# A change to a kernel

A Trainium2 kernel in raw Bass. Each change is traced through the code before it is run; then its result is given, and at the end why.

## The inputs

From the reference program:

~~~python
kernel_name = 'mk_gnn_preln_d4_gnn_r32_810ac8'
~~~

The reference program's inputs, by name, type and shape:

~~~text
x: float32 [3125, 64]
src: int32 [103125]
dst: int32 [103125]
edge_attr_64: float32 [103125, 64]
edge_attr_8: float32 [103125, 8]
edge_weight: float32 [103125]
L0_gnn_W: float32 [64, 64]
L0_gnn_a: float32 [1, 128]
L0_gnn_ln_gamma: float32 [64]
L0_gnn_ln_beta: float32 [64]
L1_gnn_Wk1: float32 [64, 64]
L1_gnn_Wk2: float32 [64, 64]
L1_gnn_Wk3: float32 [64, 576]
L1_gnn_Wv1: float32 [64, 64]
L1_gnn_Wv2: float32 [64, 64]
L1_gnn_Wv3: float32 [64, 576]
L1_gnn_W_logit: float32 [128, 4]
L1_gnn_W_out: float32 [576, 64]
L2_gnn_W: float32 [64, 64]
L2_gnn_a_src: float32 [64]
L2_gnn_a_dst: float32 [64]
L2_gnn_b: float32 [64]
L3_gnn_attn_w: float32 [128]
~~~

## The kernel

This version passes the check below. Parts that the changes do not touch are left out, as marked.

~~~python
from contextlib import ExitStack, contextmanager
import concourse.bass as bass
from concourse import mybir
P = 128
N, D, E = 3125, 64, 103125
NB = -(-N // P)
NP = NB * P
W = 808
K = 4
T = W // K
TW = K * P
S = 8
# ... lines 13 to 46 left out
class Steps:
    def __init__(self, eng, sem):
        self.eng, self.sem, self.n, self.var = eng, sem, 0, None
    def ran(self, ins):
        ins.then_inc(self.sem, 1)
        self.n += 1
    def settle(self):
        if self.var is None:
            if self.n:
                self.eng.wait_ge(self.sem, self.n)
        else:
            self.eng.wait_ge(self.sem, self.var + self.n)
    def do(self, ins):
        self.ran(ins)
        self.settle()
    @contextmanager
    def loop(self, trips, steps):
        n = self.n
        with self.eng.Fori(0, trips) as i:
            self.var = i * steps
            yield i
            assert self.n - n == steps, (self.n - n, steps)
        self.var, self.n = None, n + trips * steps
def build(nc, x_in, src_in, dst_in, dst_before, dst_after, ea64, ea8, ew, w0, a0, gam, bet, wk1, wk2, wk3, wv1, wv2, wv3,
# ... lines 71 to 88 left out
    with ExitStack() as ctx:
        def sb(name, shape, dt=F32):
            return ctx.enter_context(nc.sbuf_tensor(name, shape, dt))
        def sem(name):
            return ctx.enter_context(nc.semaphore(name))
# ... lines 94 to 114 left out
        proj = sb("proj", [P, NB, D + 3])
        feat, score_of, other_of = proj[:, :, 2:D + 2], proj[:, :, 0], proj[:, :, 1]
# ... lines 117 to 128 left out
        lowest = sb("lowest", [P, 1])
# ... lines 130 to 143 left out
        ptile = [cv(N) for _ in range(2)]
# ... lines 145 to 188 left out
        ctile4 = [*ctile, m_row[:, 0:N], spare]
        unused = big_m.bitcast(BF16)[:, 0:N]
        stile4 = [*stile, spare, m_row[:, 0:N]]
        mask4 = [*mask, *(v.bitcast(BF16)[:, 0:N] for v in ptile)]
        ot = arena[0:D + 1, NP + 2 * N:NP + 2 * N + NP]
        mx = [sb(f"mx{i}", [P, 4]) for i in range(4)]
        slope_score = sb("slope_score", [P, NB])
        lw = [sb(f"lw{i}", [P, D]) for i in range(2)]
# ... lines 197 to 253 left out
        table = sb("table", [P, 2])
        carryc = sb("carryc", [P, D])
        banks = ctx.enter_context(nc.psum_tensor("banks", [P, 8 * COLS], F32))
        ps = [banks[:, i * COLS:(i + 1) * COLS] for i in range(8)]
        phase = sem("phase")
        pe_go, pool_go, dve_go = sem("pe_go"), sem("pool_go"), sem("dve_go")
        dve_steps = sem("dve_steps")
        loaded, wloaded, consts = sem("loaded"), sem("wloaded"), sem("consts")
        setup_d, setup_p, setup_a = sem("setup_d"), sem("setup_p"), sem("setup_a")
        walk_in, key_ps, key_sb = sem("walk_in"), sem("key_ps"), sem("key_sb")
        hot_ready = sem("hot_ready")
        counted_ps, summed = sem("counted_ps"), sem("summed")
        apart_sb, left_ready, left_go = sem("apart_sb"), sem("left_ready"), sem("left_go")
        flushed = [sem(f"flushed{i}") for i in range(2)]
        win_in = [sem(f"win_in{i}") for i in range(2)]
        relaid_sb = sem("relaid_sb")
        relaid_out = [sem(f"relaid_out{i}") for i in range(4)]
        placed_zeroed, placed_out, seed_in = sem("placed_zeroed"), sem("placed_out"), sem("seed_in")
        counted, shifted = sem("counted"), sem("shifted")
        first_in = [sem(f"first_in{i}") for i in range(2)]
        row_found = [sem(f"row_found{i}") for i in range(NF)]
        row_counted = sem("row_counted")
        rows_ready = sem("rows_ready")
        ln_var, ln_std, h_ready = sem("ln_var"), sem("ln_std"), sem("h_ready")
        ht_ps, ht_sb = sem("ht_ps"), sem("ht_sb")
        proj_ps, proj_sb, brow_ps, brow_sb = sem("proj_ps"), sem("proj_sb"), sem("brow_ps"), sem("brow_sb")
        c_in = [sem(f"c_in{i}") for i in range(2)]
        c4_in = [sem(f"c4_in{i}") for i in range(4)]
        mask_in = [sem(f"mask_in{i}") for i in range(4)]
        mask_out = [sem(f"mask_out{i}") for i in range(2)]
        row_maxed, bias_ready, scored = sem("row_maxed"), sem("bias_ready"), sem("scored")
        sp_go = sem("sp_go")
        masked, maxed = sem("masked"), sem("maxed")
        arg_ready, exp_ready, p_ready, pv_done = (
            sem("arg_ready"), sem("exp_ready"), sem("p_ready"), sem("pv_done"))
        mt_ps, mt_sb, stat_sb, mrow_ps, mrow_sb = (
            sem("mt_ps"), sem("mt_sb"), sem("stat_sb"), sem("mrow_ps"), sem("mrow_sb"))
        ot_sb, agg_ps = sem("ot_sb"), sem("agg_ps")
        act_q, act_a, act_r = sem("act_q"), sem("act_a"), sem("act_r")
        table_out = sem("table_out")
        ea_in = [sem(f"ea_in{i}") for i in range(2)]
        gathered = [sem(f"gathered{i}") for i in range(2)]
        xs_out = [sem(f"xs_out{i}") for i in range(2)]
        hs_out = [sem(f"hs_out{i}") for i in range(2)]
        u_ready, ut_ps, ut_sb = sem("u_ready"), sem("ut_ps"), sem("ut_sb")
        sht_in = [sem(f"sht_in{i}") for i in range(2)]
        h1_ps, h1_sb, h2_ps, h2k_sb, h2v_sb = (
            sem("h1_ps"), sem("h1_sb"), sem("h2_ps"), sem("h2k_sb"), sem("h2v_sb"))
        tb_ps, bt_sb, half_k, yk_ps, prod_sb, lg_ps, lg_sb = (
            sem("tb_ps"), sem("bt_sb"), sem("half_k"), sem("yk_ps"), sem("prod_sb"), sem("lg_ps"), sem("lg_sb"))
        fold_ps, fold_sb = sem("fold_ps"), sem("fold_sb")
        chain_d, chain_p = sem("chain_d"), sem("chain_p")
        split_in, ot_clear, weights_in = sem("split_in"), sem("ot_clear"), sem("weights_in")
        split_sb, split_out = sem("split_sb"), [sem(f"split_out{i}") for i in range(2)]
        raw_in = [sem(f"raw_in{i}") for i in range(2)]
        tile_in = [sem(f"tile_in{i}") for i in range(2)]
        hidden_in = [sem(f"hidden_in{i}") for i in range(2)]
        xa_sb, xa_ps, xat_sb = sem("xa_sb"), sem("xa_ps"), sem("xat_sb")
        tv_ps, y_ps, dt_sb, vt_sb, msg_ps, msg_sb, msgx_ps, run_sb = (
# ... lines 313 to 319 stand in the diff
        x_ready, x_out = sem("x_ready"), sem("x_out")
        def barrier(eng, k):
            eng.drain().then_inc(phase, 1)
            eng.wait_ge(phase, 5 * k)
        def at(sem_, value, eng):
            if not (isinstance(value, int) and value <= 0):
                eng.wait_ge(sem_, value)
        def fence(eng, go):
            eng.sem_inc(go, 1)
        def panel(g):
            lo = g * WIDE
            n = WIDE if g < PANELS - 1 else WN - lo
            return lo, n, (GN - 1 + lo + n - 1) // 4
        def copied_after(g, i):
            return 4 * (59 + 4 * g) + 1 + 2 * i
        def stored_after(g, i):
            return 4 * (60 + 4 * g + i)
        block = ctx.enter_context(nc.Block())
        def each(first, last, body):
            for b in range(first, last):
                body(b, b % 4, b // 4, b // 2)
        @block.sync
        def _(sp):
            sp.dma_start(walkc, const[:, C_ALL:C_END]).then_inc(walk_in, 16)
            for tile, rows in ((dgi, dst_in), (sgi, src_in)):
                rows = rows.rearrange("p w -> (p w)").rearrange("(g n) -> g n", n=GE)
                sp.dma_start(tile[:, 0, :], rows[0:P, :]).then_inc(walk_in, 16)
                sp.dma_start(tile[0:G1, 1, :], rows[P:GN, :]).then_inc(walk_in, 16)
            rows = dst_before.rearrange("p w -> (p w)").rearrange("(g n) -> g n", n=GE)
            with nc.allow_non_contiguous_dma(reason="one number of each group"):
                sp.dma_start(last_dst[:, 0:1], rows[0:P, 0:1]).then_inc(walk_in, 16)
                sp.dma_start(last_dst[0:G1, 1:2], rows[P:GN, 0:1]).then_inc(walk_in, 16)
            sp.dma_start(cst[:, :], const[:, 0:C_ALL]).then_inc(consts, 16)
            sp.dma_start(srci[:, :], src_in).then_inc(loaded, 16)
            sp.dma_start(dsti[:, :], dst_in).then_inc(loaded, 16)
            sp.dma_start(dprev, dst_before).then_inc(loaded, 16)
            sp.dma_start(dnext, dst_after).then_inc(loaded, 16)
            sp.wait_ge(setup_d, 1)
            sp.dma_start(x[:, 0:NB - 1, :], x_in[0:(NB - 1) * P, :].rearrange("(b p) f -> p b f", p=P)).then_inc(loaded, 16)
            sp.dma_start(x[0:N - (NB - 1) * P, NB - 1, :], x_in[(NB - 1) * P:N, :]).then_inc(loaded, 16)
            sp.dma_start(wtmp[:, 0, :], w0).then_inc(wloaded, 16)
            sp.dma_start(wtmp[:, 1, :], w2).then_inc(wloaded, 16)
            with nc.allow_non_contiguous_dma(reason="columns of 64 numbers"):
                for k in range(2):
                    sp.dma_start(vtmp[:, 0, k:k + 1], a0[0, k * D:(k + 1) * D].rearrange("(d o) -> d o", o=1)).then_inc(wloaded, 16)
                sp.dma_start(vtmp[:, 1, 0:1], a2s.rearrange("(d o) -> d o", o=1)).then_inc(wloaded, 16)
                sp.dma_start(vtmp[:, 1, 1:2], a2d.rearrange("(d o) -> d o", o=1)).then_inc(wloaded, 16)
                for k in range(2):
                    sp.dma_start(main[:, 2, k:k + 1], aw3[k * D:(k + 1) * D].rearrange("(d o) -> d o", o=1)).then_inc(wloaded, 16)
            for dest, row in ((gamb, gam), (betb, bet), (b2b, b2)):
                sp.dma_start(dest[:, :], row.rearrange("(o d) -> o d", o=1).to_broadcast([P, D])).then_inc(wloaded, 16)
            sp.wait_ge(setup_d, 2)
            sp.dma_start(h_table[NP:HROWS, :], zeros[:, 0:D]).then_inc(table_out, 16)
            sp.dma_start(carry_rows.rearrange("(p b) f -> p (b f)", p=P), zeros[:, 0:HROWS // P * D]).then_inc(carry_zeroed, 16)
            def flush(q, par):
                sp.wait_ge(summed, q * 4 + 4)
                if not isinstance(q, int):
                    fence(sp, sp_go)
                sp.dma_start(slots_v[q], fbuf[par]).then_inc(flushed[par], 16)
            def store_panel(g, i):
                lo, n, _ = panel(g)
                cols = min(n * WD, N - lo * WD)
                b, nb = QUARTERS[i]
                sp.wait_ge(relaid_sb, 4 * g + i + 1)
                sp.dma_start(c_cols[:, b:b + nb, lo * WD:lo * WD + cols],
                             relaid[i][:, 0:nb * n * WD].rearrange("p (b f) -> p b f", b=nb)[:, :, 0:cols]).then_inc(relaid_out[i], 16)
            for i in range(SL // 8):
                for par in range(2):
                    flush(i * 2 + par, par)
                lo = i * CROW
                if lo < W * D:
                    n = min(CROW, W * D - lo)
                    sp.dma_start(placed_v[:, lo:lo + n], zeros[:, 0:n]).then_inc(placed_zeroed, 16)
            for g in range(PANELS):
                for i in range(4):
                    if stored_after(g, i) >= SL:
                        store_panel(g, i)
            for i in range(4):
                sp.wait_ge(relaid_out[i], 16 * PANELS)
            def load4(b, r):
                sp.dma_start(ctile4[r % 4], c_rows[b]).then_inc(c4_in[r % 4], 16)
            sp.wait_ge(placed_zeroed, 16 * -(-W * D // CROW))
            sp.wait_ge(table_out, 16)
            sp.wait_ge(carry_zeroed, 16)
            for b in range(4):
                load4(b, b)
            barrier(sp, 1)
            def load_pass(rows, tiles, arrived, used, base):
                n = len(tiles)
                def one(b, r, quarter=None, half=None):
                    if not (isinstance(b, int) and b < n):
                        sp.wait_ge(used, b + (base + 1 - n))
                        if not isinstance(b, int):
                            fence(sp, sp_go)
                    sp.dma_start(tiles[r % n], rows[bass.ds(b, 1), :, :].rearrange("o p f -> (o p) f")).then_inc(arrived[r % n], 16)
                for b in range(n):
                    one(b, b)
                each(n, NB, one)
            def store_mask(b, r):
                sp.wait_ge(masked, b + 1)
                if not isinstance(b, int):
                    fence(sp, sp_go)
# ... lines 422 to 428 stand in the diff
            for b in range(2):
                store_mask(b, b)
            each(2, NB - 2, turn4)
            for b in range(NB - 2, NB):
                store_mask(b, b % 4)
            for par in range(2):
                sp.wait_ge(mask_out[par], 16 * (13 - par))
            def load_components(c):
                sp.dma_start(raw[c % 2], ea8[c]).then_inc(raw_in[c % 2], 16)
            def store_components(c):
                sp.wait_ge(split_sb, c + 1)
                for v in range(2):
                    for k in range(3):
                        sp.dma_start(sh_rows[v, c, k * S:(k + 1) * S, :].rearrange("s (g n) -> (s g) n", g=CT),
                                     parts[v][k][c % 2]).then_inc(split_out[c % 2], 16)
            def components_stored(c):
                sp.wait_ge(split_out[c % 2], 16 * 6 * (c // 2 + 1))
            sp.wait_ge(p_ready, NB)
            sp.wait_ge(agg_ps, 4)
            load_components(0)
            load_components(1)
            sp.dma_start(wedge, ew).then_inc(split_in, 16)
            sp.wait_ge(setup_p, 1)
            for k in range(2):
                r = slice(k * D, (k + 1) * D)
                sp.dma_start(w1[r, 0:D], wk1).then_inc(wloaded, 16)
                sp.dma_start(w1[r, D:P], wv1).then_inc(wloaded, 16)
                sp.dma_start(wb[0:D, r], wk2).then_inc(wloaded, 16)
                sp.dma_start(wk3n[r, :], wk3).then_inc(wloaded, 16)
                sp.dma_start(wv3n[r, :], wv3).then_inc(wloaded, 16)
                sp.dma_start(wl[r, 0, 0, 4 * k:4 * k + 4], wlog[D:2 * D, :]).then_inc(wloaded, 16)
                sp.dma_start(wl[r, 0, 1, 4 * k:4 * k + 4], wlog[0:D, :]).then_inc(wloaded, 16)
            sp.dma_start(wb[D:P, 0:D], wv2).then_inc(wloaded, 16)
            for k in range(2):
                sp.dma_start(wo[4 + k][k * D:(k + 1) * D, :], wout[0:D, :]).then_inc(wloaded, 16)
            wout_v = wout[D:D * 9, :].rearrange("(d s) o -> s d o", s=S)
            for s_ in range(S):
                half = s_ % 2
                sp.dma_start(wo[s_ // 2][half * D:(half + 1) * D, :], wout_v[s_]).then_inc(wloaded, 16)
            def p1_load(t, par):
                sp.dma_start(eat[par], ea64[bass.ds(t, 1), :, :].rearrange("o p f -> (o p) f")).then_inc(ea_in[par], 16)
            def p1_first(t, par):
                sp.dma_start(first[par], placed_v[:, bass.ds(t * (K * D), K * D)]).then_inc(first_in[par], 16)
            def p1_components(t, par):
                for k in range(2):
                    sp.dma_start(sht[par][D * k:D * k + 3 * S, :], sh_rows[0, t // CT, :, t % CT * TW:(t % CT + 1) * TW]).then_inc(sht_in[par], 16)
            def p1_rows(t, par, n):
                sp.wait_ge(gathered[par], n)
                sp.dma_start(xs_dump[:, bass.ds(t * (K * D), K * D)], xs[par]).then_inc(xs_out[par], 16)
            def p1_value(t, par):
                sp.wait_ge(h2v_sb, t + 1)
                sp.dma_start(hs_dump[bass.ds(t, 1), :, :].rearrange("o d n -> (o d) n"), h2v[par][0:D, :]).then_inc(hs_out[par], 16)
            full = K * 16
            def p1_turn(t, par, n, more=True):
                p1_rows(t, par, n)
                if more:
                    sp.wait_ge(u_ready, t + 1)
                    p1_first(t + 2, par)
# ... lines 487 to 529 left out
            for par in range(2):
                p2_rows(par, par)
                p2_hidden(par, par)
            barrier(sp, 3)
            for t in range(T):
                if t + 2 < T:
                    sp.wait_ge(xa_sb, t + 1)
                    p2_rows(t + 2, t % 2)
                if t > 1:
                    sp.wait_ge(y_ps, t * 5 - 5)
                    p2_hidden(t, t % 2)
                if t > 3:
                    p2_store(t - 4, t % 2)
            for t in range(T - 4, T):
                p2_store(t, t % 2)
            for par in range(2):
                sp.wait_ge(run_out[par], 16 * (T // 2))
            barrier(sp, 4)
            sp.wait_ge(carry_out, 16)
            sp.dma_start(agg[:, :, 0:D], carry_rows[0:NP, :].rearrange("(b p) f -> p b f", p=P)).then_inc(carries_in, 16)
            barrier(sp, 5)
            for k, layer in enumerate((2, 3)):
                if k:
                    sp.wait_ge(pv_done, PV * 2)
                load_pass(mask_rows, mask4, mask_in, maxed, NB * k)
                load_pass(c_rows, ctile, c_in, p_ready, NB * (1 + k))
            barrier(sp, 6)
            sp.wait_ge(x_ready, 1)
            sp.dma_start(out[0:(NB - 1) * P, :].rearrange("(b p) f -> p b f", p=P), x[:, 0:NB - 1, :]).then_inc(x_out, 16)
            sp.dma_start(out[(NB - 1) * P:N, :], x[0:N - (NB - 1) * P, NB - 1, :]).then_inc(x_out, 16)
            sp.wait_ge(x_out, 32)
        @block.gpsimd
        def _(pool):
            def landed(q):
                pool.wait_ge(flushed[0], 16 * (q // 2 + 1))
                pool.wait_ge(flushed[1], 16 * ((q + 1) // 2))
            def gather_panel(g):
                lo, n, _ = panel(g)
                if g >= 2:
                    pool.wait_ge(relaid_sb, 4 * g - 4)
                for w in range(lo, lo + n):
                    q = min(max((GN - 1 + lo + n - 1) // 4, 53 + 4 * g + (w - lo) // 3), SL // 4 - 1)
                    if (w - lo) % 3 == 0:
                        landed(q)
                    pool.indirect_dma_start(out=win[g % 2][:, (w - lo) * BW:(w - lo + 1) * BW], out_offset=None, in_=slots[0:(q + 1) * 4 * P, :],
                                            in_offset=bass.IndirectOffsetOnAxis(ap=slot_i[:, w:w + 1], axis=0)).then_inc(win_in[g % 2], 16)
            def find_rows(lo, hi):
                for b in range(lo, hi):
                    if b >= NF:
                        pool.wait_ge(row_counted, b - NF + 1)
                    pool.indirect_dma_start(out=found[b % NF], out_offset=None, in_=dst_in,
                                            in_offset=bass.IndirectOffsetOnAxis(ap=row_i[:, b:b + 1], axis=0)).then_inc(row_found[b % NF], 16)
            pool.wait_ge(rows_ready, 1)
            find_rows(0, NB)
            pool.wait_ge(row_counted, NB)
            for g in range(PANELS):
                gather_panel(g)
            pool.wait_ge(placed_zeroed, 16 * -(-W * D // CROW))
# ... lines 588 to 593 stand in the diff
                z = pool.memset(v, 0.0)
            z.then_inc(setup_p, 1)
            for b in range(NB):
                if b in (0, HALVES[1][0]):
                    pool.wait_ge(h_ready, 3 if b == 0 else 4)
                pool.indirect_dma_start(out=placed, out_offset=bass.IndirectOffsetOnAxis(ap=start_i[:, b:b + 1], axis=0),
                                        in_=h[:, b, :], in_offset=None).then_inc(placed_out, 16)
            pool.wait_ge(table_out, 32)
            pool.indirect_dma_start(out=seed[:, :], out_offset=None, in_=h_table,
                                    in_offset=bass.IndirectOffsetOnAxis(ap=dsti[:, 0:1], axis=0)).then_inc(seed_in, 16)
            def p1_gather(t, par, n):
                if n is not None:
                    pool.wait_ge(xs_out[par], n * 16)
                    pool.wait_ge(u_ready, t - 1)
                if not isinstance(t, int):
                    fence(pool, pool_go)
                for k in range(K):
                    if k == 1:
                        at(bt_sb, t * 2 - 5, pool)
                    elif k == 2:
                        at(prod_sb, t - 3, pool)
                    elif k == 3:
                        at(bt_sb, t * 2 - 4, pool)
                    pool.indirect_dma_start(out=xs[par][:, k * D:(k + 1) * D], out_offset=None, in_=h_table,
                                            in_offset=bass.IndirectOffsetOnAxis(ap=srci[:, t * K + k:t * K + k + 1], axis=0)).then_inc(gathered[par], 16)
            pool.wait_ge(loaded, 16 * 6)
            p1_gather(0, 0, None)
            p1_gather(1, 1, None)
            for t in range(2, T):
                p1_gather(t, t % 2, t // 2)
            barrier(pool, 2)
# ... lines 625 to 631 stand in the diff
                pool.wait_ge(msgr_sb, t + 1)
                at(run_sb, t, pool)
                at(run_out[par], t // 2 * 16, pool)
                for c in range(K):
                    before = run[par][:, (c - 1) * D:c * D] if c else run[1 - par][:, (K - 1) * D:K * D]
                    summing.do(pool.tensor_tensor(carried, before, same_prev[:, t * K + c:t * K + c + 1].to_broadcast([P, D]), ALU.mult))
                    step = pool.tensor_tensor(run[par][:, c * D:(c + 1) * D], carried, msgr[:, c * D:(c + 1) * D], ALU.add)
                    if c < K - 1:
                        summing.do(step)
                    else:
                        step.then_inc(run_sb, 1)
            def p2_xa(t, par):
                pool.wait_ge(tile_in[par], (t // 2 + 1) * 16)
                at(xa_ps, t - 1, pool)
                ac = logit.rearrange("p h c -> p c h")[:, t * K:(t + 1) * K, :]
                o = xa[par].rearrange("p (c f) -> p c f", c=K)
                i0 = xs2[par].rearrange("p (c f) -> p c f", c=K)
                for hd, (lo, hi) in enumerate(HEADS):
                    pool.tensor_tensor(o[:, :, lo:hi], i0[:, :, lo:hi], ac[:, :, hd:hd + 1].to_broadcast([P, K, hi - lo]), ALU.mult)
                pool.tensor_tensor(x0[par].rearrange("p (c f) -> p c f", c=K), i0, ac[:, :, 0:1].to_broadcast([P, K, D]), ALU.mult).then_inc(xa_sb, 1)
            for t in range(T + 4):
                if t < T:
                    p2_xa(t, t % 2)
                if t > 3:
                    p2_run(t - 4, t % 2)
            barrier(pool, 4)
            for b in range(NB):
                if b == 9:
                    pool.wait_ge(chain_d, 9)
                    pool.indirect_dma_start(out=carry_rows, out_offset=bass.IndirectOffsetOnAxis(ap=carry_i[:, 0:1], axis=0),
                                            in_=carryc[:, :], in_offset=None).then_inc(carry_out, 16)
                pool.indirect_dma_start(out=got[:, b, :], out_offset=None, in_=run_rows,
                                        in_offset=bass.IndirectOffsetOnAxis(ap=end_i[:, b:b + 1], axis=0)).then_inc(sums_in[b >= HALVES[1][0]], 16)
            barrier(pool, 5)
            barrier(pool, 6)
        @block.tensor
        def _(pe):
            pe.wait_ge(setup_d, 3)
            def over_groups(dest, left, right):
                for h, n in enumerate((P, G1)):
                    last = pe.matmul(dest, left(h, n), right[h][0:n, :], start=h == 0, stop=h == 1)
                return last
            def select(bank, of, k):
                over_groups(ps[bank][:, 0:SL], lambda h, n: of[0:n, h, k * P:(k + 1) * P], chosen).then_inc(key_ps, 1)
            over_groups(ps[7][:, 0:SL], lambda h, n: minus[0:n, :], passed)
            over_groups(ps[6][:, 0:WN], lambda h, n: ones[0:n, :], ended).then_inc(key_ps, 1)
            for k in range(KE):
                select(k, dgf, k)
            for k in range(KE):
                if k == 2:
                    pe.wait_ge(key_sb, 2)
                select(4 + k, keyf, k)
            for k in range(KE):
                pe.wait_ge(key_sb, 3 + k)
                select(k, lowf, k)
            def step(s, r):
                pe.wait_ge(hot_ready, s + 1)
                pe.wait_ge(left_ready, s + 1)
                at(summed, s - 1, pe)
                if not isinstance(s, int):
                    fence(pe, pe_go)
# ... lines 693 to 736 left out
            def sums(base, rows):
                def body(b, par, i):
                    pe.wait_ge(p_ready, b + (base + 1))
                    if not isinstance(b, int):
                        fence(pe, pe_go)
                    for j in range(NJ):
                        n = min(COLS, N - j * COLS)
                        last = pe.matmul(ps[j][0:rows, 0:n], proj[:, b, 2:rows + 2] if base else lw[par][:, :], ptile[par][:, j * COLS:j * COLS + n],
# ... lines 745 to 888 left out
            def p2_back(t):
                pe.wait_ge(msg_sb, t + 1)
                at(msgr_sb, t, pe)
# ... lines 892 to 926 left out
            for k, layer in enumerate((2, 3)):
# ... lines 928 to 934 left out
                for i in range(2):
                    pe.wait_ge(stat_sb, 2 * k + i + 1)
                    for b in range(NB):
# ... lines 938 to 940 left out
                        last = pe.transpose(ps[bank % 8][:, (b % 4) * P:(b % 4 + 1) * P], stat[:, 2 + i, b:b + 1].to_broadcast([P, P]), ident)
# ... lines 942 to 948 left out
        def _(act):
# ... lines 950 to 1006 left out
            def l0_mask(b, r, quarter, half):
                act.wait_ge(c4_in[r], quarter * 16 + 16)
                if not (isinstance(b, int) and b < 2):
                    act.wait_ge(row_maxed, b - 1)
                    act.wait_ge(mask_out[r % 2], half * 16)
                act.activation(mask[r % 2], ctile4[r], ACT.Relu, bias=big[:, :], scale=-BIG).then_inc(masked, 1)
            def l0_score(b, r):
                act.wait_ge(bias_ready, b + 1)
                at(exp_ready, b - 1, act)
                act.activation(stile[r % 2], brow[:, 0:N], ACT.Identity, bias=mx[r][:, 0:1], scale=0.2).then_inc(scored, 1)
            def l0_exp(b, r):
                act.wait_ge(arg_ready, b + 1)
                at(pv_done, b - 1, act)
                act.activation(ptile[r % 2], stile[r % 2], ACT.Exp).then_inc(exp_ready, 1)
# ... lines 1021 to 1105 left out
            def p2_back(t):
                act.wait_ge(msgx_ps, t + 1)
                at(run_sb, t, act)
                act.activation(msgr, ps[7][:, 0:TW // 2], ACT.Copy).then_inc(msgr_sb, 1)
# ... lines 1110 to 1119 left out
            for k, layer in enumerate((2, 3)):
# ... lines 1121 to 1128 left out
                def score(b, r):
                    act.activation(stile4[r], big_m[:, 0:N], ACT.Identity,
                                   bias=proj[:, b, 0:1]).then_inc(scored, 1)
                def exp(b, r):
                    act.wait_ge(arg_ready, b + (NB * (1 + k) + 1))
                    at(pv_done, b + (PV * (1 + k) - 1), act)
                    act.activation(ptile[r % 2], stile4[r], ACT.Exp).then_inc(exp_ready, 1)
# ... lines 1136 to 1156 left out
        def _(dve):
            st = Steps(dve, dve_steps)
            do, ran, settle = st.do, st.ran, st.settle
# ... lines 1160 to 1175 left out
            settle()
# ... lines 1177 to 1182 left out
            settle()
# ... lines 1184 to 1186 left out
            settle()
            for h_, r in halves:
                ran(V.scalar_tensor_tensor(chosen[h_][r, :], iota20[r, 0:SL], limit_before[r, h_:h_ + 1], passed[h_][r, :], ALU.is_gt, ALU.subtract))
# ... lines 1190 to 1192 left out
            ran(V.memset(proj[:, :, D + 2:D + 3], 1.0))
            dve.wait_ge(consts, 16)
            ran(V.tensor_copy(out=sel[:, :, :], in_=cst[:, C_SEL:C_SEL + 4 * P].rearrange("p (j m) -> p j m", j=4)))
            settle()
# ... lines 1197 to 1205 left out
            for k in range(KE):
                dve.wait_ge(key_ps, 2 + k)
                V.tensor_tensor(offset[:, k, :], ps[k][:, 0:SL], base20, ALU.subtract).then_inc(key_sb, 1)
            dve.wait_ge(loaded, 16 * 6)
            ran(V.tensor_tensor(same_prev[:, :], dsti[:, :], dprev, ALU.is_equal))
            ran(V.tensor_tensor(same_next[:, :], dsti[:, :], dnext, ALU.is_equal))
            ran(V.tensor_copy(out=firstc[:, 0:1], in_=dsti[:, 0:1]))
            for k in range(KE):
                dve.wait_ge(key_ps, 6 + k)
                ran(V.tensor_tensor(col_key[:, k, :], ps[4 + k][:, 0:SL], base20, ALU.subtract))
            ran(V.memset(keep[:, 0:1], 0.0))
            ran(V.tensor_tensor(keep[:, 1:SL], base20[:, 1:SL], base20[:, 0:SL - 1], ALU.is_equal))
# ... lines 1218 to 1224 left out
            settle()
            signal(left_go)
            def hot(s, r):
                at(counted_ps, s - 3, dve)
                for k in range(KE):
                    made = V.tensor_scalar(col_hot[r][:, k * BW:(k + 1) * BW], iota16[:, 0:BW], col_key[:, k, bass.ds(s, 1)], None, ALU.is_equal)
                made.then_inc(hot_ready, 1)
            def total(s, j, n):
# ... lines 1233 to 1236 left out
                if isinstance(s, int) and s == 0:
# ... lines 1238 to 1253 left out
            def row_search(s):
                if s == 14:
                    V.tensor_scalar(diag0, ident, firstc[:, 0:1], None, ALU.mult).then_inc(setup_d, 1)
                if s == 24:
                    dve.wait_ge(setup_a, 1)
                    do(V.tensor_copy(out=frow, in_=ps[0][:, 0:P]))
                    do(V.tensor_tensor(c3_, frow.rearrange("p (o n) -> p o n", o=1).to_broadcast([P, NB, P]),
                                       nid.rearrange("p (b o) -> p b o", o=1).to_broadcast([P, NB, P]), ALU.is_le))
# ... lines 1262 to 1265 left out
                if 48 <= s < 48 + 4 * NB and s % 4 == 0:
# ... lines 1267 to 1269 left out
                    V.scalar_tensor_tensor(junk_b, found[b % NF], nid[:, b:b + 1], ones[:, 0:1].to_broadcast([P, W]),
                                           ALU.is_le, ALU.mult, accum_out=cnt_in[:, b:b + 1]).then_inc(row_counted, 1)
                if s == 150:
# ... lines 1273 to 1276 left out
                    settle()
                    V.tensor_copy(out=upto[:, 1:2], in_=cnt[:, 0:1]).then_inc(counted, 1)
                if s == 160:
                    dve.wait_ge(shifted, 1)
                    do(V.tensor_tensor(exist[:, :], cnt, ps[3][:, 0:NB], ALU.subtract))
# ... lines 1282 to 1301 left out
                        copy_panel(*copies[i * 8 + 8 + j])
            for s in range(SL - 8, SL):
                if s + 2 < SL:
                    hot(s + 2, (s + 2) % 4)
                total(s, s % 8, 16 * (SL // 8 - 1))
                if s in copies:
                    copy_panel(*copies[s])
            for i in range(4):
                copy_panel(INSIDE, i)
            ran(V.tensor_reduce(out=nfull[:, 0:1], in_=same_prev[:, :], op=ALU.min, axis=AX))
            ran(V.tensor_reduce(out=nfull[:, 1:2], in_=same_next[:, :], op=ALU.min, axis=AX))
            for i in range(4):
                copy_panel(INSIDE + 1, i)
            dve.wait_ge(setup_a, 2)
            ran(V.tensor_copy(out=main[:, 0, 2:D + 2], in_=ps[1][0:D, 0:D]))
            ran(V.tensor_copy(out=wtmp[:, 2, :], in_=ps[2][0:D, 0:D]))
            ran(V.tensor_copy(out=main[:, 1, 2:D + 2], in_=wtmp[:, 1, :]))
            ran(V.tensor_copy(out=main[:, 2, 2:D + 2], in_=ident[0:D, 0:D]))
            signal(setup_d)
            dve.wait_ge(setup_a, 3)
            ran(V.tensor_copy(out=main[:, 0, 0:2], in_=ps[3][0:D, 0:2]))
            ran(V.tensor_copy(out=main[:, 1, 0:2], in_=ps[4][0:D, 0:2]))
            settle()
            ran(V.tensor_scalar(vrep[:, :], ones[0:D, :], main[:, 0, 1:2], None, ALU.mult))
            signal(setup_d)
            def bc(v):
                return v.rearrange("p (b o) -> p b o", o=1).to_broadcast([P, v.shape[1], D])
            def norm(src, dest, n, part, relu=0):
                r = slice(*HALVES[part])
                do(V.tensor_reduce(out=stat[:, 0, r], in_=src[:, r, :], op=ALU.add, axis=AX))
                do(V.tensor_scalar(stat[:, 1, r], stat[:, 0, r], 1.0 / D, None, ALU.mult))
                do(V.tensor_tensor(dest[:, r, :], src[:, r, :], bc(stat[:, 1, r]), ALU.subtract))
                do(V.tensor_tensor(tmp_n[:, r, :], dest[:, r, :], dest[:, r, :], ALU.mult))
                V.tensor_reduce(out=stat[:, 2, r], in_=tmp_n[:, r, :], op=ALU.add, axis=AX).then_inc(ln_var, 1)
                dve.wait_ge(ln_std, n)
                do(V.reciprocal(out=stat[:, 0, r], in_=stat[:, 3, r]))
                do(V.tensor_tensor(dest[:, r, :], dest[:, r, :], bc(stat[:, 0, r]), ALU.mult))
                if relu:
                    V.tensor_scalar(dest[:, r, :], dest[:, r, :], 0.0, None, ALU.max).then_inc(h_ready, 1)
                    dve.wait_ge(h_ready, relu)
            def projections(k):
                for g in range(4):
                    n = min(7, NB - 7 * g)
                    dve.wait_ge(proj_ps, 4 * k + g + 1)
                    V.tensor_copy(out=proj[:, 7 * g:7 * g + n, 0:D + 2], in_=ps[g][:, 0:n * (D + 2)].rearrange("p (b f) -> p b f", b=n)).then_inc(proj_sb, 1)
                dve.wait_ge(proj_sb, 4 * (k + 1))
            for i in range(4):
                copy_panel(INSIDE + 2, i)
            for part in range(2):
                norm(x, h, 1 + part, part, 1 + part)
            for i in range(4):
                copy_panel(INSIDE + 3, i)
            projections(0)
            for i in range(4):
                copy_panel(INSIDE + 4, i)
            dve.wait_ge(brow_sb, NJ)
            do(V.tensor_scalar(firstc[:, 1:2], nid[:, 0:1], float(NP), firstc[:, 0:1], ALU.add, ALU.subtract))
            do(V.scalar_tensor_tensor(firstc[:, 1:2], firstc[:, 1:2], nfull[:, 1:2], firstc[:, 0:1], ALU.mult, ALU.add))
# ... lines 1360 to 1379 stand in the diff
            def l0_back(b, r):
# ... lines 1381 to 1391 stand in the diff
            do(V.tensor_reduce(out=lowest[:, :], in_=brow[:, 0:N], op=ALU.min, axis=AX))
            l0_top(0, 0)
            l0_top(1, 1)
            l0_mid(0, 0)
            l0_turn(0, 0, 0, 0)
            l0_turn(1, 1, 0, 0)
            each(2, NB - 2, l0_turn)
            l0_mid(NB - 1, (NB - 1) % 4)
            l0_back(NB - 2, (NB - 2) % 4)
            l0_back(NB - 1, (NB - 1) % 4)
            def collect(k, rows, part):
                for g in (0, 1) if part == 0 else (2, 3):
                    n = min(7, NB - 7 * g)
                    dve.wait_ge(agg_ps, 4 * k + g + 1)
                    ran(V.tensor_copy(out=agg[:, 7 * g:7 * g + n, 0:rows], in_=ps[g][:, 0:n * rows].rearrange("p (b f) -> p b f", b=n)))
                settle()
            def row_bc(v):
                return v.rearrange("p (o f) -> p o f", o=1)
            def clear_tail(k):
                dve.wait_ge(pv_done, PV * (k + 1))
                V.memset(ot[:, N:NP], 0.0).then_inc(ot_clear, 1)
            clear_tail(0)
            for part in range(2):
                r = slice(*HALVES[part])
                row = [P, r.stop - r.start, D]
                collect(0, D, part)
                do(V.tensor_tensor(h[:, r, :], agg[:, r, 0:D], feat[:, r, :], ALU.add))
                norm(h, h, 3 + 2 * part, part)
                do(V.tensor_tensor(h[:, r, :], h[:, r, :], row_bc(gamb[:, :]).to_broadcast(row), ALU.mult))
                do(V.tensor_tensor(h[:, r, :], h[:, r, :], row_bc(betb[:, :]).to_broadcast(row), ALU.add))
                do(V.tensor_tensor(x[:, r, :], x[:, r, :], h[:, r, :], ALU.add))
                norm(x, h, 4 + 2 * part, part, 3 + part)
            def split_step(c, i):
                r = c % 2
                if i == 0:
                    dve.wait_ge(raw_in[r], 16 * (c // 2 + 1))
                    at(split_out[r], 16 * 6 * (c // 2), dve)
                    ran(V.tensor_tensor(square[r], raw[r], raw[r], ALU.mult))
                    return
                v = (square if i < 5 else raw)[r]
                high, mid, low = (p[r] for p in parts[0 if i < 5 else 1])
                settle()
                if i % 4 == 1:
                    ran(V.tensor_copy(out=high, in_=v))
                elif i % 4 == 2:
                    ran(V.tensor_tensor(v, v, high, ALU.subtract))
                elif i % 4 == 3:
                    ran(V.tensor_copy(out=mid, in_=v))
                elif i == 4:
                    ran(V.tensor_tensor(low, v, mid, ALU.subtract))
                else:
                    V.tensor_tensor(low, v, mid, ALU.subtract).then_inc(split_sb, 1)
            for i in range(9):
                split_step(0, i)
            exchange = [0]
            def flipped():
                exchange[0] += 1
                signal(chain_d)
# ... lines 1450 to 1457 left out
            settle()
# ... lines 1459 to 1474 left out
            def fill(t, par, c):
                if c == 0:
                    before, keep = (seed[:, :], None) if isinstance(t, int) and t == 0 else (xd[1 - par][:, (K - 1) * D:K * D], 0)
# ... lines 1478 to 1487 left out
            def times(t, i):
# ... lines 1489 to 1491 left out
                V.tensor_tensor(bt_pair[i].rearrange("p (j n) -> p j n", j=2), banks[:, 5 * COLS:7 * COLS].rearrange("p (j n) -> p j n", j=2),
                                h2k[t % 2].rearrange("p (o n) -> p o n", o=1).to_broadcast([P, 2, TW]), ALU.mult).then_inc(bt_sb, 1)
            def product(t, par):
# ... lines 1495 to 1500 left out
                V.tensor_tensor(prod[par].rearrange("p (o n) -> p o n", o=2), ps[7].rearrange("p (o n) -> p o n", o=2),
                                ut[par].rearrange("p (o n) -> p o n", o=1).to_broadcast([P, 2, TW // 2]), ALU.mult).then_inc(prod_sb, 1)
            def p1(t):
# ... lines 1504 to 1511 left out
                if front:
                    settle()
# ... lines 1514 to 1516 left out
                if front:
                    settle()
# ... lines 1519 to 1530 left out
            def carries(chain_f, chain_b, first, op0, op1):
# ... lines 1532 to 1534 left out
                settle()
# ... lines 1536 to 1551 left out
            settle()
# ... lines 1553 to 1556 left out
            for hd in range(4):
                after(n + hd + 1)
                V.tensor_tensor(logit[:, hd, :], logit[:, hd, :], fwd[:, hd, :], ALU.subtract).then_inc(act_q, 1)
# ... lines 1560 to 1570 left out
            settle()
# ... lines 1572 to 1575 left out
            for hd in range(4):
                after(n + hd + 1)
                ran(V.scalar_tensor_tensor(bwd[:, hd, :], fwd[:, hd, :], 0.0, fwd[:, hd, :], ALU.is_equal, ALU.add))
            n = st.n - 4
            for hd in range(4):
                after(n + hd + 1)
                do(V.reciprocal(out=bwd[:, hd, :], in_=bwd[:, hd, :]))
# ... lines 1583 to 1625 left out
            for k, layer in enumerate((2, 3)):
# ... lines 1627 to 1629 left out
                def largest(b, r, quarter, half):
                    dve.wait_ge(mask_in[r], quarter * 16 + (16 + (7 if r == 0 else 6) * 16 * k))
                    at(maxed, b + NB * k, dve)
                    if b == 0:
                        V.tensor_scalar(big_m[:, 0:N], mask4[r], proj[:, b, 0:1], -1.0, ALU.subtract, ALU.mult).then_inc(maxed, 1)
                    else:
                        V.scalar_tensor_tensor(big_m[:, 0:N], mask4[r], proj[:, b, 0:1], big_m[:, 0:N], ALU.subtract, ALU.max,
                                               reverse0=True).then_inc(maxed, 1)
                each(0, NB, largest)
                settle()
# ... lines 1640 to 1647 left out
                V.tensor_tensor(stat[:, 2, :], other_of, stat[:, 1, :], ALU.subtract).then_inc(stat_sb, 1)
                V.scalar_tensor_tensor(stat[:, 3, :], other_of, slope, stat[:, 1, :], ALU.mult, ALU.subtract).then_inc(stat_sb, 1)
# ... lines 1650 to 1654 left out
                settle()
# ... lines 1656 to 1658 left out
                def rear(b, r, half):
# ... lines 1660 to 1663 left out
                    V.scalar_tensor_tensor(ptile[par], ptile[par], 1.0, ctile[par], ALU.min, ALU.mult).then_inc(p_ready, 1)
# ... lines 1665 to 1673 left out
                for part in range(2):
# ... lines 1675 to 1677 left out
                    do(V.reciprocal(out=stat[:, 1, r], in_=stat[:, 0, r]))
                    do(V.tensor_tensor(agg[:, r, 0:D], agg[:, r, 0:D], bc(stat[:, 1, r]), ALU.mult))
                    if layer == 2:
                        do(V.tensor_tensor(agg[:, r, 0:D], agg[:, r, 0:D], row_bc(b2b[:, :]).to_broadcast([P, r.stop - r.start, D]), ALU.add))
# ... lines 1682 to 1751 left out
~~~

## The check

Each version is built for the chip and then run in the instruction-level simulator with its race detector on. The run must end, and the outputs must be finite and agree with the reference within bounds. A version can fail by a data race, a semaphore race, a deadlock, NaN or inf, wrong values, a read of memory that it has not written, or a refusal by the build. The simulator fills memory that was never written with NaN and refuses most reads of bytes that still belong to an earlier tile.

## Change 1, to the kernel above

~~~diff
--- before.py
+++ after.py
@@ -313,7 +313,7 @@
             sem("tv_ps"), sem("y_ps"), sem("dt_sb"), sem("vt_sb"), sem("msg_ps"), sem("msg_sb"),
             sem("msgx_ps"), sem("run_sb"))
         half_ps = sem("half_ps")
-        msgr_sb, pool_steps = sem("msgr_sb"), sem("pool_steps")
+        msgr_sb, pool_steps, weighed = sem("msgr_sb"), sem("pool_steps"), sem("weighed")
         run_out = [sem(f"run_out{i}") for i in range(2)]
         carry_zeroed, carries_in = sem("carry_zeroed"), sem("carries_in")
         carry_out, sums_in = sem("carry_out"), [sem(f"sums_in{i}") for i in range(2)]
@@ -422,7 +422,7 @@
                 sp.dma_start(mask_rows[bass.ds(b, 1), :, :].rearrange("o p f -> (o p) f"), mask[r % 2]).then_inc(mask_out[r % 2], 16)
             def turn4(b, r, quarter, half):
                 store_mask(b, r)
-                sp.wait_ge(p_ready, b - 1)
+                sp.wait_ge(weighed, b - 1)
                 if not isinstance(b, int):
                     fence(sp, sp_go)
                 load4(b + 2, r + 2)
@@ -588,6 +588,25 @@
             pool.wait_ge(carry_zeroed, 16)
             pool.wait_ge(table_out, 16)
             barrier(pool, 1)
+            summing = Steps(pool, pool_steps)
+            def l0_bias(b):
+                sc, m = proj[:, b, 0:1], mx[b % 4]
+                pool.wait_ge(row_maxed, b + 1)
+                summing.do(pool.tensor_scalar(m[:, 1:2], m[:, 0:1], lowest[:, :], sc, ALU.max, ALU.add))
+                summing.do(pool.tensor_scalar(m[:, 2:3], m[:, 1:2], 0.2, m[:, 1:2], ALU.mult, ALU.max))
+                summing.do(pool.tensor_scalar(m[:, 1:2], m[:, 2:3], -1.0, sc, ALU.mult, ALU.add))
+                summing.do(pool.tensor_scalar(m[:, 0:1], sc, 0.2, None, ALU.mult))
+                pool.tensor_tensor(m[:, 0:1], m[:, 0:1], m[:, 2:3], ALU.subtract).then_inc(bias_ready, 1)
+            def l0_weight(b):
+                m = mx[b % 4]
+                pool.wait_ge(weighed, b + 1)
+                pool.tensor_scalar(lw[b % 2][:, 0:D], feat[:, b, :], m[:, 2:3], None, ALU.mult).then_inc(p_ready, 1)
+            l0_bias(0)
+            l0_bias(1)
+            for b in range(NB):
+                if b + 2 < NB:
+                    l0_bias(b + 2)
+                l0_weight(b)
             pool.wait_ge(p_ready, NB)
             pool.wait_ge(agg_ps, 4)
             for v in (wb, wl, k3[4], wo[4], wo[5], sht[0], sht[1]):
@@ -625,7 +644,6 @@
             for v in sht2:
                 z = pool.memset(v, 0.0)
             z.then_inc(setup_p, 1)
-            summing = Steps(pool, pool_steps)
             summing.do(pool.memset(run[1], 0.0))
             barrier(pool, 3)
             def p2_run(t, par):
@@ -1360,20 +1378,13 @@
             do(V.tensor_copy(out=carry_i[:, :], in_=firstc[:, 1:2]))
             barrier(dve, 1)
             def l0_top(b, r, between=None):
-                sc = proj[:, b, 0:1]
                 dve.wait_ge(masked, b + 1)
-                if not isinstance(b, int):
-                    fence(dve, dve_go)
                 m = mx[r]
                 V.tensor_tensor_reduce(out=unused, in0=brow[:, 0:N], in1=mask[r % 2], scale=1.0, scalar=-3.0e38,
                                        op0=ALU.subtract, op1=ALU.max, accum_out=m[:, 0:1]).then_inc(row_maxed, 1)
                 if between:
                     between()
                 dve.wait_ge(row_maxed, b + 1)
-                do(V.tensor_scalar(m[:, 1:2], m[:, 0:1], lowest[:, :], sc, ALU.max, ALU.add))
-                do(V.scalar_tensor_tensor(m[:, 2:3], m[:, 1:2], 0.2, m[:, 1:2], ALU.mult, ALU.max))
-                ran(V.tensor_scalar(m[:, 1:2], m[:, 2:3], -1.0, sc, ALU.mult, ALU.add))
-                V.scalar_tensor_tensor(m[:, 0:1], sc, 0.2, m[:, 2:3], ALU.mult, ALU.subtract).then_inc(bias_ready, 1)
             def l0_mid(b, r):
                 dve.wait_ge(scored, b + 1)
                 V.scalar_tensor_tensor(stile[r % 2], brow[:, 0:N], mx[r][:, 1:2], stile[r % 2], ALU.add, ALU.max).then_inc(arg_ready, 1)
@@ -1381,11 +1392,9 @@
                 at(pv_done, b - 1, dve)
                 dve.wait_ge(exp_ready, b + 1)
                 m, par = mx[r], r % 2
-                ran(V.scalar_tensor_tensor(ptile[par], ptile[par], 1.0, ctile4[r], ALU.min, ALU.mult, accum_out=m[:, 3:4]))
-                settle()
+                do(V.scalar_tensor_tensor(ptile[par], ptile[par], 1.0, ctile4[r], ALU.min, ALU.mult, accum_out=m[:, 3:4]))
                 do(V.tensor_scalar(m[:, 2:3], m[:, 3:4], 0.0, m[:, 3:4], ALU.is_equal, ALU.add))
-                do(V.reciprocal(out=m[:, 2:3], in_=m[:, 2:3]))
-                V.tensor_scalar(lw[par][:, 0:D], feat[:, b, :], m[:, 2:3], None, ALU.mult).then_inc(p_ready, 1)
+                V.reciprocal(out=m[:, 2:3], in_=m[:, 2:3]).then_inc(weighed, 1)
             def l0_turn(b, r, quarter, half):
                 l0_top(b + 2, (r + 2) % 4, lambda: l0_mid(b + 1, (r + 1) % 4))
                 l0_back(b, r)
~~~

### Trace

1. Hunks in order.
 - Hunk 1 adds semaphore `weighed`.
 - Hunk 2: SP's `turn4` waits on `weighed` instead of `p_ready` before reloading `ctile4`.
 - Hunk 3: Pool gains `summing`, `l0_bias`, `l0_weight` and a loop after barrier 1. It touches `mx[0..3]`, `lowest`, `proj`, `lw[0..1]`, `row_maxed`, `bias_ready`, `weighed`, `p_ready` and `pool_steps`.
 - Hunk 4 removes the later creation of `summing`.
 - Hunk 5: DVE's `l0_top` loses the fence and four small instructions, and with them the `bias_ready` increment.
 - Hunk 6: DVE's `l0_back` ends at the reciprocal with `weighed`; the `lw` product and its `p_ready` leave DVE.

2. Names and operands. `lowest`, `mx` and `proj` come from `sb(...)` with F32, as does `lw`, all before the Block, so Pool's closures see them. All are SBUF, so the Trainium skill's PSUM page, which bars GpSimd from PSUM, is not violated; `brow` stays with DVE and ACT. The Pool forms are `tensor_scalar` and `tensor_tensor`. The two-pointer case uses `lowest[:, :]` and `sc`, both [P,1] fp32. The former `scalar_tensor_tensor` forms were rewritten: max(0.2*m1, m1) becomes a `tensor_scalar` with 0.2 and pointer `m[:, 1:2]`, and 0.2*sc - m2 becomes a multiply and a `tensor_tensor` subtract. The values are the same expressions.

3. First reads on Pool. Is `lowest` written before `l0_bias(0)`? DVE runs `do(V.tensor_reduce(out=lowest...` after barrier 1 and settles; only then does `l0_top(0, 0)` issue the reduce that increments `row_maxed`. Pool's `pool.wait_ge(row_maxed, b + 1)` at value 1 therefore covers both `mx[0][:, 0:1]` and `lowest`. `proj` is complete at `dve.wait_ge(proj_sb, 4 * (k + 1))`, ahead of barrier 1.

4. Inside `l0_bias`. Op 1 writes column 1 and settles; op 2 reads column 1, writes column 2 and settles; op 3 reads column 2, writes column 1 and settles; op 4 writes column 0 and settles; op 5 reads columns 0 and 2, writes column 0, and increments `bias_ready`. `do` increments `pool_steps` and waits for `self.n`, with `var` None, so the values are 4, 8, ..., 100 after 25 turns. Every read-after-write on Pool is behind a completed wait. The later `summing.do(pool.memset(run[1], 0.0))` continues at 101 on the same object, so hunk 4 leaves no reset count.

5. Consumers of the bias. ACT's `l0_score` waits `bias_ready` b+1, then reads column 0. DVE's `l0_mid` waits `scored` b+1, which follows `bias_ready`, and reads column 1, written by settled op 3. Both are covered, through one more hop than before.

6. Slot reuse in `mx`, with b=0 and b=4.
 - DVE `l0_top(4)` writes column 0 of `mx[0]`. The last readers and writers of that column are Pool op 5 of b=0 and ACT score 0; DVE already passed `scored` 1 in `l0_mid(0)`.
 - Pool `l0_bias(4)` writes column 1, last read by `l0_mid(0)`. Pool waits `row_maxed` 5, which is incremented by an instruction behind `l0_mid(0)`, and DVE waited `exp_ready` 1 in between, itself after `arg_ready` 1.
 - Pool `l0_bias(4)` writes column 2, which DVE's reciprocal of b=0 wrote (Pool waited `weighed` 1) and Pool's `l0_weight(0)` read. Pool order is bias 2, weight 0, bias 3, weight 1, bias 4. The two Pool accesses use the same partitions. The GPSIMD page's warning concerns partitions that a different core wrote, while here each core meets only its own; what orders the two accesses here is the settles of bias 3, which lie after weight 0 in the queue. PE order adds more: `row_maxed` 5 comes in turn 2's `l0_top`, and the settles of bias 3 lie after weight 0 in the queue.
 - DVE `l0_back(0)` writes column 2 after `exp_ready` 1, which follows `scored` 1 and so Pool's op 5.

7. `l0_weight`. Pool waits `weighed` b+1, incremented by the reciprocal, whose input was settled by the `do` just before. It writes `lw[b % 2]`, read by PE for b-2. Is that write held back? `l0_back(b)` starts with `at(pv_done, b - 1, dve)`; at b=2 that is 1, so PE's turn 0 is finished before `weighed` 3. PE waits `p_ready` b+1, which now follows `weighed`, which follows the settled `ptile` product. Both `ptile` and `lw` are ordered for PE.

8. `ctile4` reuse. At b=2, SP loads tile 4 into `ctile4[0]` after `weighed` 1. Its readers are ACT's mask 0, whose `masked` was awaited in `store_mask`, and `l0_back(0)`, finished before `weighed` 1. At b=22 it loads tile 24 after `weighed` 21, meaning `l0_back(20)` is over, in slot 0. That closes.

9. Removed waits on DVE. The lost settles stood between reduces and `l0_mid`. `unused` is written by successive reduces, and each `l0_top` still ends with `dve.wait_ge(row_maxed, b + 1)`. `stile` passes to ACT through `arg_ready`. The fence ran only for a non-integer b; `each` is a Python range, so it never fired.

10. Deadlock. DVE: top 0, top 1, mid 0, top 2, mid 1, back 0. Pool: bias 0, bias 1, bias 2, weight 0. Mid 0 needs bias 0, which needs top 0; mid 1 needs bias 1, which needs top 1. Bias 2 needs top 2, which precedes mid 1 on DVE. Weight 0 needs back 0. Back 2 needs `pv_done` 1, hence weight 0, hence bias 2, already available. In a middle turn 12: top 14, mid 13, back 12 needs `pv_done` 11, hence weight 10, behind bias 12, whose top ran in turn 10. At the tail, b=23 and 24 skip the bias; backs 23 and 24 give `weighed` 24 and 25. ACT's call order stands in left-out lines; it gets `bias_ready` no later in the dependency order than before.

11. `p_ready` now has two incrementers, Pool for counts 1 to 25 and DVE in `rear` afterwards. Can they mix? Pool reaches `pool.wait_ge(p_ready, NB)` before barrier 2, and DVE's layers 2 and 3 come after later barriers, so counts above 25 are only DVE's. SP's and Pool's waits for NB are met only by Pool's increments. `bias_ready` and `weighed` have one source each in printed lines.

12. After the loop, DVE's `clear_tail(0)` waits `pv_done` PV before `h` and `stat` change, and that follows all of Pool's `p_ready`. Pool's memsets come after its own weights and `agg_ps` 4.

13. Weighing. No fault survives. The riskiest new access is Pool's rewriting of `mx[b % 4]` four turns later and its `lw` write; they are closed by `pool.wait_ge(row_maxed, b + 1)` together with the settles in `l0_bias`, and by `at(pv_done, b - 1, dve)` carried through `weighed`. What remains uncertain is ACT's unseen call order and the builder's acceptance of the Pool forms. The forecast is a pass.

Verdict before the run: it passes the check (chance of passing: 87 in 100).

### Result

The version passed the check. It also gave the right result on a Trainium2 chip.

## Why change 1 passed

A near version was refused by the build:

~~~text
AssertionError: tensor_tensor on nc.gpsimd: divide with in0 dt.float32, in1 dt.float32 and out dt.float32 has no Pool-engine datapath: with a floating-point out the Pool engine runs only pow, or add, subtract and mult on floating-point inputs (neuron-cc: NCC_IBIR766 "the Pool engine only supports pow/add/subtract/mult for float TensorTensor", or NCC_IXCG966 / NCC_IXCG083 when in0 is a 32- or 64-bit integer); use nc.vector.tensor_tensor
  line 1757, in kernel: build(nc, *args, out)
  line 561, in build: @block.gpsimd
  line 610, in _: l0_weight(b)
  line 604, in l0_weight: pool.tensor_tensor(lw[b % 2][:, 0:D], feat[:, b, :], m[:, 2:3].to_broadcast([P, D]), ALU.divide).then_inc(p_ready, 1)
~~~

From that version to this one:

~~~diff
--- before.py
+++ after.py
@@ -423,5 +423,5 @@
             def turn4(b, r, quarter, half):
                 store_mask(b, r)
-                sp.wait_ge(p_ready, b - 1)
+                sp.wait_ge(weighed, b - 1)
                 if not isinstance(b, int):
                     fence(sp, sp_go)
@@ -601,6 +601,5 @@
                 m = mx[b % 4]
                 pool.wait_ge(weighed, b + 1)
-                summing.do(pool.tensor_scalar(m[:, 2:3], m[:, 3:4], 0.0, m[:, 3:4], ALU.is_equal, ALU.add))
-                pool.tensor_tensor(lw[b % 2][:, 0:D], feat[:, b, :], m[:, 2:3].to_broadcast([P, D]), ALU.divide).then_inc(p_ready, 1)
+                pool.tensor_scalar(lw[b % 2][:, 0:D], feat[:, b, :], m[:, 2:3], None, ALU.mult).then_inc(p_ready, 1)
             l0_bias(0)
             l0_bias(1)
@@ -1386,4 +1385,5 @@
                 if between:
                     between()
+                dve.wait_ge(row_maxed, b + 1)
             def l0_mid(b, r):
                 dve.wait_ge(scored, b + 1)
@@ -1393,5 +1393,7 @@
                 dve.wait_ge(exp_ready, b + 1)
                 m, par = mx[r], r % 2
-                V.scalar_tensor_tensor(ptile[par], ptile[par], 1.0, ctile4[r], ALU.min, ALU.mult, accum_out=m[:, 3:4]).then_inc(weighed, 1)
+                do(V.scalar_tensor_tensor(ptile[par], ptile[par], 1.0, ctile4[r], ALU.min, ALU.mult, accum_out=m[:, 3:4]))
+                do(V.tensor_scalar(m[:, 2:3], m[:, 3:4], 0.0, m[:, 3:4], ALU.is_equal, ALU.add))
+                V.reciprocal(out=m[:, 2:3], in_=m[:, 2:3]).then_inc(weighed, 1)
             def l0_turn(b, r, quarter, half):
                 l0_top(b + 2, (r + 2) % 4, lambda: l0_mid(b + 1, (r + 1) % 4))
~~~

The easiest place to break was the split of the normalising step between DVE and Pool. The code keeps the division off Pool: DVE runs `V.reciprocal(out=m[:, 2:3], in_=m[:, 2:3]).then_inc(weighed, 1)`, after a `do` that settles column 2. Pool then waits `pool.wait_ge(weighed, b + 1)` and runs only a multiply by that per-partition value.

The near version left the zero guard to Pool as a `tensor_scalar`, and the division as `tensor_tensor(..., ALU.divide)`. The message states the deciding rule: with a floating-point output, Pool's `tensor_tensor` runs only pow, or add, subtract and mult on floating-point inputs. It names `l0_weight`, the function those lines stand in. The only `tensor_tensor` on Pool in the passing `l0_bias` and `l0_weight` is the `ALU.subtract` in `l0_bias`, inside that list.

The rest holds in the code. `row_maxed` covers `lowest` and column 0 before `l0_bias`, the settles order its columns, `bias_ready` is followed by `scored` before DVE reads column 1, and `at(pv_done, b - 1, dve)` guards DVE's write of `ptile` directly and Pool's write of `lw` through `weighed`.

The trace in hindsight. The forecast was right. Steps 4, 7 and 10 decided it, with step 2 checking the operand forms.

One phrase in step 6 is false: "PE order adds more: `row_maxed` 5 comes in turn 2's `l0_top`". That increment is issued by DVE, and the settles cited next are Pool's; PE orders nothing there.

The recounts agree: `pool_steps` 100 after 25 biases, tile 24 loaded after `weighed` 21, and weight 10 behind bias 12.

Step 13's doubt about the builder accepting the Pool forms is settled by the pass. ACT's call order, left out, gave no hang in this run. Steps 7 and 12 also rest on where PE increments `pv_done`, in left-out lines.

To carry over. When small arithmetic moves from DVE to Pool, check each instruction's ALU operation against what Pool can run: a floating-point divide in `tensor_tensor` is refused. Then follow the new semaphore hop to each reader and slot reuse.
